# A change to a kernel

A Trainium2 kernel in Tile for eight cores. Each change is traced through the code before it is run; then its result is given, and at the end why.

## The inputs

From the reference program:

~~~python
kernel_name = 'mk_adj_ffn_d1_adj_r2_81d2a6'
~~~

The reference program's inputs, by name, type and shape, before any split over the cores:

~~~text
x: bfloat16 [2048, 512]
adj: bfloat16 [2048, 2048]
L0_gnn_W_q: bfloat16 [512, 512]
L0_gnn_b_q: bfloat16 [512]
L0_gnn_W_k: bfloat16 [512, 512]
L0_gnn_b_k: bfloat16 [512]
L0_gnn_W_v: bfloat16 [512, 512]
L0_gnn_b_v: bfloat16 [512]
L0_ffn_Wr: bfloat16 [512, 8]
L0_ffn_Wg_s: bfloat16 [512, 1024]
L0_ffn_Wu_s: bfloat16 [512, 1024]
L0_ffn_Wd_s: bfloat16 [1024, 512]
L0_ffn_Wg: bfloat16 [8, 512, 1024]
L0_ffn_Wu: bfloat16 [8, 512, 1024]
L0_ffn_Wd: bfloat16 [8, 1024, 512]
~~~

## The kernel

This version passes the check below.

~~~python
import concourse.bass as bass
from concourse import mybir
from concourse.masks import make_identity
BF = mybir.dt.bfloat16
F32 = mybir.dt.float32
U32 = mybir.dt.uint32
ALU = mybir.AluOpType
AF = mybir.ActivationFunctionType
AX = mybir.AxisListType
GROUPS = [list(range(8))]
C = 96
NEG = 10000.0
def input_shard_spec():
    return {
        "x": (("core_a", "core_b", "hbm"), None),
        "adj": (("core_a", "core_b", "hbm"), None),
    }
def gather(tc, out, src):
    with tc.collective(replica_groups=GROUPS, shared_outs=[out], sems=1) as cc:
        (recv,) = cc.sems
        inc = cc.remote_dma_broadcast_einops(out, src, remote_sem=recv, repeat="R p f -> S p R f")
        cc.wait_inc(recv, inc, acquire=[out])
def alltoall(tc, out, src):
    with tc.collective(replica_groups=GROUPS, shared_outs=[out], sems=1) as cc:
        (recv,) = cc.sems
        inc = cc.remote_dma_broadcast_einops(out, src, remote_sem=recv, rearrange="R p S f -> S p R f")
        cc.wait_inc(recv, inc, acquire=[out])
def kernel(tc, ins, outs):
    nc = tc.nc
    x, adj = ins["x"], ins["adj"]
    out = outs[0]
    pid = nc.sync.partition_id()
    with tc.sbuf_pool(name="sb", bufs=1) as sb, tc.sbuf_pool(name="wk", bufs=2) as wk, \
            tc.psum_pool(name="ps", bufs=6) as psp, tc.psum_pool(name="psy", bufs=1) as psy:
        def ps(shape, dt=F32):
            return psp.tile(shape, dt, name="ps", tag="mm")
        xs = sb.tile([128, 2, 512], BF, name="xs")
        nc.sync.dma_start(out=xs[:], in_=x[:, :].rearrange("(n p) d -> p n d", p=128))
        wq = sb.tile([128, 4, 512], BF, name="wq")
        wkk = sb.tile([128, 4, 512], BF, name="wkk")
        nc.scalar.dma_start(out=wq[:], in_=ins["L0_gnn_W_q"][:, :].rearrange("(n p) d -> p n d", p=128))
        nc.sync.dma_start(out=wkk[:], in_=ins["L0_gnn_W_k"][:, :].rearrange("(n p) d -> p n d", p=128))
        bq = sb.tile([128, 4], BF, name="bq")
        bk = sb.tile([128, 4], BF, name="bk")
        bvb = sb.tile([128, 512], BF, name="bvb")
        nc.scalar.dma_start(out=bq[:], in_=ins["L0_gnn_b_q"][:].rearrange("(n p) -> p n", p=128))
        nc.scalar.dma_start(out=bk[:], in_=ins["L0_gnn_b_k"][:].rearrange("(n p) -> p n", p=128))
        nc.scalar.dma_start(out=bvb[:], in_=ins["L0_gnn_b_v"][:].unsqueeze(0).to_broadcast((128, 512)))
        wr = sb.tile([128, 4, 8], BF, name="wr")
        nc.scalar.dma_start(out=wr[:], in_=ins["L0_ffn_Wr"][:, :].rearrange("(n p) e -> p n e", p=128))
        adjs = sb.tile([128, 2, 2048], BF, name="adjs", tag="adjs")
        nc.sync.dma_start(out=adjs[:], in_=adj[:, :].rearrange("(n p) d -> p n d", p=128))
        wv = sb.tile([128, 4, 512], BF, name="wv")
        nc.sync.dma_start(out=wv[:], in_=ins["L0_gnn_W_v"][:, :].rearrange("(n p) d -> p n d", p=128))
        ident = sb.tile([128, 128], BF, name="ident")
        make_identity(nc, ident[:])
        ltri = sb.tile([128, 128], BF, name="ltri")
        nc.gpsimd.memset(ltri[:], 1.0)
        nc.gpsimd.affine_select(out=ltri[:], in_=ltri[:], pattern=[[1, 128]], compare_op=ALU.is_gt, fill=0.0, base=0, channel_multiplier=-1)
        ones = sb.tile([128, 128], BF, name="ones")
        nc.gpsimd.memset(ones[:], 1.0)
        iota1 = sb.tile([128, C], BF, name="iota1")
        nc.gpsimd.iota(iota1[:], pattern=[[1, C]], base=1, channel_multiplier=0, allow_small_or_imprecise_dtypes=True)
        iota8 = sb.tile([128, 8], F32, name="iota8")
        nc.gpsimd.iota(iota8[:], pattern=[[1, 8]], base=0, channel_multiplier=0, allow_small_or_imprecise_dtypes=True)
        mhalf = sb.tile([128, 2], F32, name="mhalf")
        nc.gpsimd.memset(mhalf[:], -0.5)
        def layernorm(src, dst, nm):
            st = sb.tile([128, 2, 6], F32, name="st" + nm)
            mv = sb.tile([128, 2, 2], F32, name="mv" + nm)
            rs = sb.tile([128, 2], F32, name="rs" + nm)
            for i in range(2):
                nc.vector.bn_stats(out=st[:, i], in_=src[:, i])
                nc.vector.bn_aggr(out=mv[:, i], in_=st[:, i])
            nc.gpsimd.tensor_scalar(out=rs[:], in0=mv[:, :, 1], scalar1=1e-5, scalar2=None, op0=ALU.add)
            nc.gpsimd.tensor_tensor(out=rs[:], in0=rs[:], in1=mhalf[:], op=ALU.pow)
            for i in range(2):
                nc.vector.tensor_scalar(out=dst[:, i], in0=src[:, i], scalar1=mv[:, i, 0:1], scalar2=rs[:, i:i + 1], op0=ALU.subtract, op1=ALU.mult)
        def transpose_own(src, dst):
            for i in range(2):
                pt = ps([128, 4, 128], BF)
                for c in range(4):
                    nc.tensor.transpose(pt[:, c], src[:, i, 128 * c:128 * c + 128], ident[:])
                (nc.vector.tensor_copy if i == 0 else nc.scalar.copy)(out=dst[:, :, 128 * i:128 * i + 128], in_=pt[:])
        xn = sb.tile([128, 2, 512], BF, name="xn")
        layernorm(xs, xn, "a")
        xnt = sb.tile([128, 4, 256], BF, name="xnt")
        transpose_own(xn, xnt)
        xnt_all = sb.tile([128, 8, 4, 256], BF, name="xnt_all", tag="xnta")
        gather(tc, xnt_all[:].rearrange("p r c t -> p r (c t)"), xnt[:].rearrange("p c t -> p (c t)"))
        xn_all = sb.tile([128, 8, 2, 512], BF, name="xn_all", tag="big")
        gather(tc, xn_all[:].rearrange("p r c t -> p r (c t)"), xn[:].rearrange("p c t -> p (c t)"))
        m = sb.tile([128, 4, 512], BF, name="m")
        for c in range(4):
            p = ps([128, 512])
            for o in range(4):
                nc.tensor.matmul(p[:], lhsT=wq[:, o, 128 * c:128 * c + 128], rhs=wkk[:, o], start=o == 0, stop=o == 3)
            nc.scalar.copy(out=m[:, c], in_=p[:])
        KS = -1.0 / (512.0 ** 0.5) / NEG
        vps = ps([128, 8])
        for c in range(4):
            for o in range(4):
                nc.tensor.matmul(vps[:, c:c + 1], lhsT=wkk[:, o, 128 * c:128 * c + 128], rhs=bq[:, o:o + 1], start=o == 0, stop=o == 3)
        for c in range(4):
            for o in range(4):
                nc.tensor.matmul(vps[:, 4 + c:5 + c], lhsT=wq[:, o, 128 * c:128 * c + 128], rhs=bk[:, o:o + 1], start=o == 0, stop=o == 3)
        gb = sb.tile([128, 4], F32, name="gb")
        wc = sb.tile([128, 4], BF, name="wc")
        nc.vector.tensor_copy(out=gb[:], in_=vps[:, 0:4])
        nc.vector.tensor_copy(out=wc[:], in_=vps[:, 4:8])
        bqb = sb.tile([128, 4, 128], BF, name="bqb")
        nc.vector.tensor_copy(out=bqb[:], in_=bq[:].unsqueeze(2).to_broadcast((128, 4, 128)))
        cps = ps([128, 2])
        for i in range(2):
            for c in range(4):
                nc.tensor.matmul(cps[:, i:i + 1], lhsT=xnt[:, c, 128 * i:128 * i + 128], rhs=wc[:, c:c + 1], start=c == 0, stop=False)
            for c in range(4):
                nc.tensor.matmul(cps[:, i:i + 1], lhsT=bqb[:, c], rhs=bk[:, c:c + 1], start=False, stop=c == 3)
        cb = sb.tile([128, 2], F32, name="cb")
        nc.vector.tensor_scalar(out=cb[:], in0=cps[:], scalar1=KS, scalar2=None, op0=ALU.mult)
        gt = sb.tile([128, 4, 256], BF, name="gt")
        for c in range(4):
            p = ps([128, 256])
            for k in range(4):
                nc.tensor.matmul(p[:], lhsT=m[:, k, 128 * c:128 * c + 128], rhs=xnt[:, k], start=k == 0, stop=k == 3)
            nc.vector.tensor_scalar(out=gt[:, c], in0=p[:], scalar1=gb[:, c:c + 1], scalar2=KS, op0=ALU.add, op1=ALU.mult)
        wvt = sb.tile([128, 4, 512], BF, name="wvt")
        for o in range(4):
            pt = ps([128, 4, 128], BF)
            for c in range(4):
                nc.tensor.transpose(pt[:, c], wv[:, o, 128 * c:128 * c + 128], ident[:])
            nc.scalar.copy(out=wvt[:, :, 128 * o:128 * o + 128], in_=pt[:])
        x1 = sb.tile([128, 2, 512], F32, name="x1")
        at = sb.tile([128, 16, 256], BF, name="at", tag="at")
        ssum = sb.tile([128, 2], F32, name="ssum")
        rsum = sb.tile([128, 2], F32, name="rsum")
        for i in range(2):
            t = sb.tile([128, 2048], F32, name="t%d" % i)
            mm4 = sb.tile([128, 4], F32, name="mm4%d" % i)
            mn = sb.tile([128, 1], F32, name="mn%d" % i)
            for r in range(4):
                p = ps([128, 512])
                for c in range(4):
                    nc.tensor.matmul(p[:], lhsT=gt[:, c, 128 * i:128 * i + 128], rhs=xnt_all[:, 2 * r:2 * r + 2, c, :], start=c == 0, stop=c == 3)
                sl = slice(512 * r, 512 * r + 512)
                nc.vector.scalar_tensor_tensor(out=t[:, sl], in0=p[:], scalar=cb[:, i:i + 1], in1=adjs[:, i, sl], op0=ALU.add, op1=ALU.mult)
                nc.vector.scalar_tensor_tensor(out=t[:, sl], in0=t[:, sl], scalar=0.0, in1=t[:, sl], op0=ALU.is_equal, op1=ALU.add)
                nc.vector.tensor_reduce(out=mm4[:, r:r + 1], in_=t[:, sl], axis=AX.X, op=ALU.min)
            nc.vector.tensor_reduce(out=mn[:], in_=mm4[:], axis=AX.X, op=ALU.min)
            nc.vector.tensor_scalar(out=mn[:], in0=mn[:], scalar1=NEG, scalar2=None, op0=ALU.mult)
            pe = sb.tile([128, 2048], BF, name="pe%d" % i)
            nc.scalar.activation(out=pe[:], in_=t[:], func=AF.Exp, bias=mn[:], scale=-NEG, accum_out=ssum[:, i:i + 1])
            nc.vector.reciprocal(out=rsum[:, i:i + 1], in_=ssum[:, i:i + 1])
            for g in range(4):
                pt = ps([128, 4, 128], BF)
                for k in range(4):
                    kk = 4 * g + k
                    nc.tensor.transpose(pt[:, k], pe[:, 128 * kk:128 * kk + 128], ident[:])
                (nc.vector.tensor_copy if g % 2 == 0 else nc.scalar.copy)(out=at[:, 4 * g:4 * g + 4, 128 * i:128 * i + 128], in_=pt[:])
        ptt = sb.tile([128, 4, 256], BF, name="ptt")
        for c in range(4):
            p = ps([128, 256])
            for k in range(16):
                nc.tensor.matmul(p[:], lhsT=xn_all[:, k // 2, k % 2, 128 * c:128 * c + 128], rhs=at[:, k], start=k == 0, stop=k == 15)
            (nc.vector.tensor_copy if c % 2 == 0 else nc.scalar.copy)(out=ptt[:, c], in_=p[:])
        o1 = sb.tile([128, 2, 512], F32, name="o1")
        for i in range(2):
            p = ps([128, 512])
            for c in range(4):
                nc.tensor.matmul(p[:], lhsT=ptt[:, c, 128 * i:128 * i + 128], rhs=wvt[:, c], start=c == 0, stop=c == 3)
            nc.vector.scalar_tensor_tensor(out=o1[:, i], in0=p[:], scalar=rsum[:, i:i + 1], in1=bvb[:], op0=ALU.mult, op1=ALU.add)
            nc.vector.scalar_tensor_tensor(out=x1[:, i], in0=o1[:, i], scalar=0.0, in1=xs[:, i], op0=ALU.max, op1=ALU.add)
        wg = sb.tile([128, 4, 1024], BF, name="wg")
        wu = sb.tile([128, 4, 1024], BF, name="wu")
        wd = sb.tile([128, 8, 512], BF, name="wd")
        wgs = sb.tile([128, 4, 1024], BF, name="wgs")
        wus = sb.tile([128, 4, 1024], BF, name="wus")
        wds = sb.tile([128, 8, 512], BF, name="wds")
        nc.sync.dma_start(out=wgs[:], in_=ins["L0_ffn_Wg_s"][:, :].rearrange("(n p) f -> p n f", p=128))
        nc.sync.dma_start(out=wus[:], in_=ins["L0_ffn_Wu_s"][:, :].rearrange("(n p) f -> p n f", p=128))
        nc.sync.dma_start(out=wds[:], in_=ins["L0_ffn_Wd_s"][:, :].rearrange("(n p) f -> p n f", p=128))
        for wt, nm in ((wg, "L0_ffn_Wg"), (wu, "L0_ffn_Wu"), (wd, "L0_ffn_Wd")):
            nc.sync.dma_start(out=wt[:], in_=ins[nm][bass.ds(pid, 1), :, :].rearrange("e (n p) f -> p (e n) f", p=128))
        h = sb.tile([128, 2, 512], BF, name="h")
        layernorm(x1, h, "b")
        ht = sb.tile([128, 4, 256], BF, name="ht")
        transpose_own(h, ht)
        lps = ps([128, 2, 8])
        for i in range(2):
            for c in range(4):
                nc.tensor.matmul(lps[:, i], lhsT=ht[:, c, 128 * i:128 * i + 128], rhs=wr[:, c], start=c == 0, stop=c == 3)
        lg = sb.tile([128, 2, 8], F32, name="lg")
        nc.vector.tensor_copy(out=lg[:], in_=lps[:])
        top = sb.tile([128, 2, 8], F32, name="top")
        idx = sb.tile([128, 2, 8], U32, name="idx")
        idf = sb.tile([128, 2, 2], F32, name="idf")
        nm1 = sb.tile([128, 2], F32, name="nm1")
        es = sb.tile([128, 2, 8], F32, name="es")
        sm = sb.tile([128, 2], F32, name="sm")
        oh1 = sb.tile([128, 2, 8], F32, name="oh1")
        oh2 = sb.tile([128, 2, 8], F32, name="oh2")
        sel = sb.tile([128, 2, 8], BF, name="sel")
        for i in range(2):
            nc.vector.max_with_indices(top[:, i], idx[:, i], lg[:, i])
        nc.vector.tensor_copy(out=idf[:], in_=idx[:, :, 0:2])
        nc.vector.tensor_scalar(out=nm1[:], in0=top[:, :, 0], scalar1=-1.0, scalar2=None, op0=ALU.mult)
        for i in range(2):
            nc.vector.tensor_scalar(out=oh1[:, i], in0=iota8[:], scalar1=idf[:, i, 0:1], scalar2=None, op0=ALU.is_equal)
            nc.vector.tensor_scalar(out=oh2[:, i], in0=iota8[:], scalar1=idf[:, i, 1:2], scalar2=None, op0=ALU.is_equal)
            nc.scalar.activation(out=es[:, i], in_=top[:, i], func=AF.Exp, bias=nm1[:, i:i + 1], accum_out=sm[:, i:i + 1])
        nc.vector.tensor_tensor(out=sel[:], in0=oh1[:], in1=oh2[:], op=ALU.add)
        pps = ps([128, 2, 8])
        nc.tensor.matmul(pps[:, 0], lhsT=ltri[:], rhs=sel[:, 0], start=True, stop=True)
        nc.tensor.matmul(pps[:, 1], lhsT=ltri[:], rhs=sel[:, 1], start=True, stop=False)
        nc.tensor.matmul(pps[:, 1], lhsT=ones[:], rhs=sel[:, 0], start=False, stop=True)
        pm = sb.tile([128, 2, 8], F32, name="pm")
        nc.vector.scalar_tensor_tensor(out=pm[:], in0=pps[:], scalar=1.0, in1=sel[:], op0=ALU.add, op1=ALU.mult)
        dsp = sb.tile([128, 2, 8, C], BF, name="dsp")
        for i in range(2):
            for e in range(8):
                nc.vector.tensor_scalar(out=dsp[:, i, e], in0=iota1[:], scalar1=pm[:, i, e:e + 1], scalar2=None, op0=ALU.is_equal)
        xd = sb.tile([128, 8, 4, C], BF, name="xd")
        for c in range(4):
            for g in range(2):
                p = ps([128, 4, C])
                for i in range(2):
                    nc.tensor.matmul(p[:], lhsT=h[:, i, 128 * c:128 * c + 128], rhs=dsp[:, i, 4 * g:4 * g + 4, :], start=i == 0, stop=i == 1)
                (nc.vector.tensor_copy if g == 0 else nc.scalar.copy)(out=xd[:, 4 * g:4 * g + 4, c, :], in_=p[:])
        xr = sb.tile([128, 8, 4, C], BF, name="xr")
        alltoall(tc, xr[:].rearrange("p r c t -> p r (c t)"), xd[:].rearrange("p r c t -> p r (c t)"))
        rS = sb.tile([128, 2], F32, name="rS")
        dd = sb.tile([128, 2], F32, name="dd")
        w1 = sb.tile([128, 2], F32, name="w1")
        w2 = sb.tile([128, 2], F32, name="w2")
        nc.vector.reciprocal(out=rS[:], in_=sm[:])
        nc.vector.scalar_tensor_tensor(out=dd[:], in0=es[:, :, 1], scalar=-1.0, in1=rS[:], op0=ALU.add, op1=ALU.mult)
        nc.scalar.activation(out=w2[:], in_=dd[:], func=AF.Exp)
        nc.vector.tensor_scalar(out=w1[:], in0=w2[:], scalar1=1.0, scalar2=None, op0=ALU.add)
        nc.vector.reciprocal(out=w1[:], in_=w1[:])
        nc.vector.tensor_tensor(out=w2[:], in0=w2[:], in1=w1[:], op=ALU.mult)
        wf = sb.tile([128, 2, 8], F32, name="wf")
        for i in range(2):
            nc.vector.tensor_scalar(out=wf[:, i], in0=oh1[:, i], scalar1=w1[:, i:i + 1], scalar2=None, op0=ALU.mult)
            nc.vector.scalar_tensor_tensor(out=wf[:, i], in0=oh2[:, i], scalar=w2[:, i:i + 1], in1=wf[:, i], op0=ALU.mult, op1=ALU.add)
        yp = [psy.tile([128, 512], F32, name="y%d" % i) for i in range(2)]
        acts = sb.tile([128, 8, 256], BF, name="acts")
        for f in range(8):
            pg, pu = ps([128, 256]), ps([128, 256])
            for c in range(4):
                nc.tensor.matmul(pg[:], lhsT=wgs[:, c, 128 * f:128 * f + 128], rhs=ht[:, c], start=c == 0, stop=c == 3)
            for c in range(4):
                nc.tensor.matmul(pu[:], lhsT=wus[:, c, 128 * f:128 * f + 128], rhs=ht[:, c], start=c == 0, stop=c == 3)
            sg = wk.tile([128, 256], BF, name="sgs")
            nc.scalar.activation(out=sg[:], in_=pg[:], func=AF.Silu)
            nc.vector.tensor_tensor(out=acts[:, f], in0=pu[:], in1=sg[:], op=ALU.mult)
        for i in range(2):
            for f in range(8):
                nc.tensor.matmul(yp[i][:], lhsT=acts[:, f, 128 * i:128 * i + 128], rhs=wds[:, f], start=f == 0, stop=False)
        dwt = sb.tile([C, 2, 8, 128], BF, name="dwt")
        for i in range(2):
            dw = sb.tile([128, 8, C], BF, name="dw%d" % i)
            for e in range(8):
                nc.vector.tensor_scalar(out=dw[:, e], in0=iota1[:], scalar1=pm[:, i, e:e + 1], scalar2=wf[:, i, e:e + 1], op0=ALU.is_equal, op1=ALU.mult)
            pt = ps([C, 8, 128], BF)
            for e in range(8):
                nc.tensor.transpose(pt[:, e], dw[:, e], ident[:])
            nc.vector.tensor_copy(out=dwt[:, i], in_=pt[:])
        act = sb.tile([128, 8, 8, C], BF, name="act", tag="xnta")
        eo = sb.tile([C, 8, 512], BF, name="eo", tag="adjs")
        for g in range(2):
            for f in range(8):
                pg, pu = ps([128, 4, C]), ps([128, 4, C])
                for c in range(4):
                    nc.tensor.matmul(pg[:], lhsT=wg[:, c, 128 * f:128 * f + 128], rhs=xr[:, 4 * g:4 * g + 4, c, :], start=c == 0, stop=c == 3)
                for c in range(4):
                    nc.tensor.matmul(pu[:], lhsT=wu[:, c, 128 * f:128 * f + 128], rhs=xr[:, 4 * g:4 * g + 4, c, :], start=c == 0, stop=c == 3)
                sg = wk.tile([128, 4, C], BF, name="sge")
                nc.scalar.activation(out=sg[:], in_=pg[:], func=AF.Silu)
                nc.vector.tensor_tensor(out=act[:, f, 4 * g:4 * g + 4, :], in0=pu[:], in1=sg[:], op=ALU.mult)
            for s in range(4 * g, 4 * g + 4):
                p = ps([C, 512])
                for f in range(8):
                    nc.tensor.matmul(p[:], lhsT=act[:, f, s, :], rhs=wd[:, f], start=f == 0, stop=f == 7)
                (nc.vector.tensor_copy if s % 2 == 0 else nc.scalar.copy)(out=eo[:, s], in_=p[:])
        er = sb.tile([C, 8, 512], BF, name="er", tag="at")
        alltoall(tc, er[:], eo[:])
        yo = sb.tile([128, 2, 512], BF, name="yo")
        for i in range(2):
            for e in range(8):
                nc.tensor.matmul(yp[i][:], lhsT=dwt[:, i, e], rhs=er[:, e], start=False, stop=e == 7)
            nc.vector.tensor_tensor(out=yo[:, i], in0=yp[i][:], in1=x1[:, i], op=ALU.add)
        ya = sb.tile([128, 8, 1024], BF, name="ya", tag="big")
        gather(tc, ya[:], yo[:].rearrange("p n d -> p (n d)"))
        nc.sync.dma_start(out=out[:, :].rearrange("(r n p) d -> p (r n) d", p=128, n=2), in_=ya[:].rearrange("p r (n d) -> p (r n) d", n=2))
~~~

## The check

Each version is built for the chip and then run in the instruction-level simulator with its race detector on. The run must end, and the outputs must be finite and agree with the reference within bounds. A version can fail by a data race, a semaphore race, a deadlock, NaN or inf, wrong values, a read of memory that it has not written, or a refusal by the build. The simulator fills memory that was never written with NaN and refuses most reads of bytes that still belong to an earlier tile. Tile gives a tile its slot at its first write; tiles of one tag take their slots in the order in which the code first writes them, while other ready work may be reordered; a deadlock over slots is found when the kernel is built.

## Change 1, to the kernel above

~~~diff
--- before.py
+++ after.py
@@ -4,11 +4,14 @@
 BF = mybir.dt.bfloat16
 F32 = mybir.dt.float32
 U32 = mybir.dt.uint32
+I32 = mybir.dt.int32
+ET = mybir.EngineType
 ALU = mybir.AluOpType
 AF = mybir.ActivationFunctionType
 AX = mybir.AxisListType
 GROUPS = [list(range(8))]
-C = 96
+C = 128
+PAY = 4 * C + 16
 NEG = 10000.0
 def input_shard_spec():
     return {
@@ -36,8 +39,8 @@
             return psp.tile(shape, dt, name="ps", tag="mm")
         xs = sb.tile([128, 2, 512], BF, name="xs")
         nc.sync.dma_start(out=xs[:], in_=x[:, :].rearrange("(n p) d -> p n d", p=128))
-        wq = sb.tile([128, 4, 512], BF, name="wq")
-        wkk = sb.tile([128, 4, 512], BF, name="wkk")
+        wq = sb.tile([128, 4, 512], BF, name="wq", tag="wq")
+        wkk = sb.tile([128, 4, 512], BF, name="wkk", tag="wkk")
         nc.scalar.dma_start(out=wq[:], in_=ins["L0_gnn_W_q"][:, :].rearrange("(n p) d -> p n d", p=128))
         nc.sync.dma_start(out=wkk[:], in_=ins["L0_gnn_W_k"][:, :].rearrange("(n p) d -> p n d", p=128))
         bq = sb.tile([128, 4], BF, name="bq")
@@ -63,34 +66,36 @@
         nc.gpsimd.iota(iota1[:], pattern=[[1, C]], base=1, channel_multiplier=0, allow_small_or_imprecise_dtypes=True)
         iota8 = sb.tile([128, 8], F32, name="iota8")
         nc.gpsimd.iota(iota8[:], pattern=[[1, 8]], base=0, channel_multiplier=0, allow_small_or_imprecise_dtypes=True)
-        mhalf = sb.tile([128, 2], F32, name="mhalf")
+        mhalf = sb.tile([128, 1], F32, name="mhalf")
         nc.gpsimd.memset(mhalf[:], -0.5)
         def layernorm(src, dst, nm):
-            st = sb.tile([128, 2, 6], F32, name="st" + nm)
-            mv = sb.tile([128, 2, 2], F32, name="mv" + nm)
-            rs = sb.tile([128, 2], F32, name="rs" + nm)
-            for i in range(2):
-                nc.vector.bn_stats(out=st[:, i], in_=src[:, i])
-                nc.vector.bn_aggr(out=mv[:, i], in_=st[:, i])
-            nc.gpsimd.tensor_scalar(out=rs[:], in0=mv[:, :, 1], scalar1=1e-5, scalar2=None, op0=ALU.add)
+            st = sb.tile([128, 6], F32, name="st" + nm)
+            mv = sb.tile([128, 2], F32, name="mv" + nm)
+            rs = sb.tile([128, 1], F32, name="rs" + nm)
+            nc.vector.bn_stats(out=st[:], in_=src)
+            nc.vector.bn_aggr(out=mv[:], in_=st[:])
+            nc.gpsimd.tensor_scalar(out=rs[:], in0=mv[:, 1:2], scalar1=1e-5, scalar2=None, op0=ALU.add)
             nc.gpsimd.tensor_tensor(out=rs[:], in0=rs[:], in1=mhalf[:], op=ALU.pow)
-            for i in range(2):
-                nc.vector.tensor_scalar(out=dst[:, i], in0=src[:, i], scalar1=mv[:, i, 0:1], scalar2=rs[:, i:i + 1], op0=ALU.subtract, op1=ALU.mult)
-        def transpose_own(src, dst):
-            for i in range(2):
-                pt = ps([128, 4, 128], BF)
-                for c in range(4):
-                    nc.tensor.transpose(pt[:, c], src[:, i, 128 * c:128 * c + 128], ident[:])
-                (nc.vector.tensor_copy if i == 0 else nc.scalar.copy)(out=dst[:, :, 128 * i:128 * i + 128], in_=pt[:])
+            nc.vector.tensor_scalar(out=dst, in0=src, scalar1=mv[:, 0:1], scalar2=rs[:], op0=ALU.subtract, op1=ALU.mult)
+        def transpose_tile(src, dst, copy):
+            pt = ps([128, 4, 128], BF)
+            for c in range(4):
+                nc.tensor.transpose(pt[:, c], src[:, 128 * c:128 * c + 128], ident[:])
+            copy(out=dst, in_=pt[:])
+        def after(inst, dep):
+            tc.add_manual_dep(inst.ins, dep.ins.name, mybir.DependencyInfo(mybir.DependencyClass.Sync, mybir.DependencyReason.DATA), reason="order")
+        def follow(inst, dep):
+            tc.add_manual_dep(inst.ins, dep.ins.name, mybir.DependencyInfo(mybir.DependencyClass.NoSync, mybir.DependencyReason.DATA), reason="order")
         xn = sb.tile([128, 2, 512], BF, name="xn")
-        layernorm(xs, xn, "a")
-        xnt = sb.tile([128, 4, 256], BF, name="xnt")
-        transpose_own(xn, xnt)
-        xnt_all = sb.tile([128, 8, 4, 256], BF, name="xnt_all", tag="xnta")
-        gather(tc, xnt_all[:].rearrange("p r c t -> p r (c t)"), xnt[:].rearrange("p c t -> p (c t)"))
+        xnt = sb.tile([128, 2, 4, 128], BF, name="xnt")
+        xnt_all = [sb.tile([128, 8, 4, 128], BF, name="xnt_all%d" % j, tag="xa%d" % j) for j in range(2)]
+        for j in range(2):
+            layernorm(xs[:, j], xn[:, j], "a%d" % j)
+            transpose_tile(xn[:, j], xnt[:, j], nc.vector.tensor_copy if j == 0 else nc.scalar.copy)
+            gather(tc, xnt_all[j][:].rearrange("p r c t -> p r (c t)"), xnt[:, j].rearrange("p c t -> p (c t)"))
         xn_all = sb.tile([128, 8, 2, 512], BF, name="xn_all", tag="big")
         gather(tc, xn_all[:].rearrange("p r c t -> p r (c t)"), xn[:].rearrange("p c t -> p (c t)"))
-        m = sb.tile([128, 4, 512], BF, name="m")
+        m = sb.tile([128, 4, 512], BF, name="m", tag="m")
         for c in range(4):
             p = ps([128, 512])
             for o in range(4):
@@ -113,182 +118,235 @@
         cps = ps([128, 2])
         for i in range(2):
             for c in range(4):
-                nc.tensor.matmul(cps[:, i:i + 1], lhsT=xnt[:, c, 128 * i:128 * i + 128], rhs=wc[:, c:c + 1], start=c == 0, stop=False)
+                nc.tensor.matmul(cps[:, i:i + 1], lhsT=xnt[:, i, c], rhs=wc[:, c:c + 1], start=c == 0, stop=False)
             for c in range(4):
                 nc.tensor.matmul(cps[:, i:i + 1], lhsT=bqb[:, c], rhs=bk[:, c:c + 1], start=False, stop=c == 3)
         cb = sb.tile([128, 2], F32, name="cb")
         nc.vector.tensor_scalar(out=cb[:], in0=cps[:], scalar1=KS, scalar2=None, op0=ALU.mult)
-        gt = sb.tile([128, 4, 256], BF, name="gt")
+        gt = sb.tile([128, 4, 2, 128], BF, name="gt")
         for c in range(4):
-            p = ps([128, 256])
+            p = ps([128, 2, 128])
             for k in range(4):
-                nc.tensor.matmul(p[:], lhsT=m[:, k, 128 * c:128 * c + 128], rhs=xnt[:, k], start=k == 0, stop=k == 3)
+                nc.tensor.matmul(p[:], lhsT=m[:, k, 128 * c:128 * c + 128], rhs=xnt[:, :, k], start=k == 0, stop=k == 3)
             nc.vector.tensor_scalar(out=gt[:, c], in0=p[:], scalar1=gb[:, c:c + 1], scalar2=KS, op0=ALU.add, op1=ALU.mult)
         wvt = sb.tile([128, 4, 512], BF, name="wvt")
         for o in range(4):
-            pt = ps([128, 4, 128], BF)
-            for c in range(4):
-                nc.tensor.transpose(pt[:, c], wv[:, o, 128 * c:128 * c + 128], ident[:])
-            nc.scalar.copy(out=wvt[:, :, 128 * o:128 * o + 128], in_=pt[:])
+            transpose_tile(wv[:, o], wvt[:, :, 128 * o:128 * o + 128], nc.scalar.copy)
+        yp = [psy.tile([128, 512], F32, name="y%d" % i) for i in range(2)]
         x1 = sb.tile([128, 2, 512], F32, name="x1")
-        at = sb.tile([128, 16, 256], BF, name="at", tag="at")
-        ssum = sb.tile([128, 2], F32, name="ssum")
-        rsum = sb.tile([128, 2], F32, name="rsum")
-        for i in range(2):
-            t = sb.tile([128, 2048], F32, name="t%d" % i)
+        h = sb.tile([128, 2, 512], BF, name="h")
+        ht = sb.tile([128, 2, 4, 128], BF, name="ht")
+        xr, wf, pm, dsp = [], [], [], []
+        gate = None
+        adjv = adjs[:].rearrange("p i (r j t) -> p i j r t", r=8, j=2)
+        def attention(i):
+            nonlocal gate
+            zt = sb.tile([128, 4, 512], BF, name="zt%d" % i, tag="zp%d" % i)
+            u = sb.tile([128, 4, 512], BF, name="u%d" % i)
             mm4 = sb.tile([128, 4], F32, name="mm4%d" % i)
             mn = sb.tile([128, 1], F32, name="mn%d" % i)
-            for r in range(4):
-                p = ps([128, 512])
+            for q in range(4):
+                j, g = q // 2, q % 2
+                p = ps([128, 4, 128])
                 for c in range(4):
-                    nc.tensor.matmul(p[:], lhsT=gt[:, c, 128 * i:128 * i + 128], rhs=xnt_all[:, 2 * r:2 * r + 2, c, :], start=c == 0, stop=c == 3)
-                sl = slice(512 * r, 512 * r + 512)
-                nc.vector.scalar_tensor_tensor(out=t[:, sl], in0=p[:], scalar=cb[:, i:i + 1], in1=adjs[:, i, sl], op0=ALU.add, op1=ALU.mult)
-                nc.vector.scalar_tensor_tensor(out=t[:, sl], in0=t[:, sl], scalar=0.0, in1=t[:, sl], op0=ALU.is_equal, op1=ALU.add)
-                nc.vector.tensor_reduce(out=mm4[:, r:r + 1], in_=t[:, sl], axis=AX.X, op=ALU.min)
+                    mm = nc.tensor.matmul(p[:], lhsT=gt[:, c, i], rhs=xnt_all[j][:, 4 * g:4 * g + 4, c, :], start=c == 0, stop=c == 3)
+                    if gate is None:
+                        gate = mm
+                nc.scalar.activation(out=zt[:, q], in_=p[:].rearrange("p a b -> p (a b)"), func=AF.Identity, bias=cb[:, i:i + 1])
+                tv = u[:, q].rearrange("p (a b) -> p a b", a=4)
+                nc.vector.tensor_tensor(out=tv, in0=zt[:, q].rearrange("p (a b) -> p a b", a=4), in1=adjv[:, i, j, 4 * g:4 * g + 4], op=ALU.mult)
+                nc.vector.tensor_scalar(out=zt[:, q], in0=u[:, q], scalar1=0.0, scalar2=None, op0=ALU.is_equal)
+                nc.vector.tensor_tensor_reduce(out=u[:, q], in0=u[:, q], in1=zt[:, q], scale=1.0, scalar=3e38, op0=ALU.add, op1=ALU.min, accum_out=mm4[:, q:q + 1])
             nc.vector.tensor_reduce(out=mn[:], in_=mm4[:], axis=AX.X, op=ALU.min)
             nc.vector.tensor_scalar(out=mn[:], in0=mn[:], scalar1=NEG, scalar2=None, op0=ALU.mult)
-            pe = sb.tile([128, 2048], BF, name="pe%d" % i)
-            nc.scalar.activation(out=pe[:], in_=t[:], func=AF.Exp, bias=mn[:], scale=-NEG, accum_out=ssum[:, i:i + 1])
-            nc.vector.reciprocal(out=rsum[:, i:i + 1], in_=ssum[:, i:i + 1])
-            for g in range(4):
-                pt = ps([128, 4, 128], BF)
-                for k in range(4):
-                    kk = 4 * g + k
-                    nc.tensor.transpose(pt[:, k], pe[:, 128 * kk:128 * kk + 128], ident[:])
-                (nc.vector.tensor_copy if g % 2 == 0 else nc.scalar.copy)(out=at[:, 4 * g:4 * g + 4, 128 * i:128 * i + 128], in_=pt[:])
-        ptt = sb.tile([128, 4, 256], BF, name="ptt")
-        for c in range(4):
-            p = ps([128, 256])
-            for k in range(16):
-                nc.tensor.matmul(p[:], lhsT=xn_all[:, k // 2, k % 2, 128 * c:128 * c + 128], rhs=at[:, k], start=k == 0, stop=k == 15)
-            (nc.vector.tensor_copy if c % 2 == 0 else nc.scalar.copy)(out=ptt[:, c], in_=p[:])
-        o1 = sb.tile([128, 2, 512], F32, name="o1")
-        for i in range(2):
+            pe = sb.tile([128, 16, 128], BF, name="pe%d" % i, tag="zp%d" % i)
+            ss2 = sb.tile([128, 2], F32, name="ss2%d" % i)
+            rsum = sb.tile([128, 1], F32, name="rsum%d" % i)
+            at = sb.tile([128, 16, 128], BF, name="at%d" % i)
+            for b in range(2):
+                nc.scalar.activation(out=pe[:, 8 * b:8 * b + 8].rearrange("p a b -> p (a b)"), in_=u[:, 2 * b:2 * b + 2].rearrange("p a b -> p (a b)"), func=AF.Exp, bias=mn[:], scale=-NEG, accum_out=ss2[:, b:b + 1])
+                for g in range(2):
+                    pt = ps([128, 4, 128], BF)
+                    for k in range(4):
+                        nc.tensor.transpose(pt[:, k], pe[:, 8 * b + 4 * g + k], ident[:])
+                    (nc.vector.tensor_copy if g == 0 else nc.scalar.copy)(out=at[:, 8 * b + 4 * g:8 * b + 4 * g + 4], in_=pt[:])
+            nc.vector.tensor_tensor(out=rsum[:], in0=ss2[:, 0:1], in1=ss2[:, 1:2], op=ALU.add)
+            nc.vector.reciprocal(out=rsum[:], in_=rsum[:])
+            ptt = sb.tile([128, 4, 128], BF, name="ptt%d" % i)
+            p = ps([128, 4, 128])
+            for c in range(4):
+                for k in range(16):
+                    nc.tensor.matmul(p[:, c], lhsT=xn_all[:, k % 8, k // 8, 128 * c:128 * c + 128], rhs=at[:, k], start=k == 0, stop=k == 15)
+            nc.vector.tensor_copy(out=ptt[:], in_=p[:])
+            o1 = sb.tile([128, 512], F32, name="o1%d" % i)
             p = ps([128, 512])
             for c in range(4):
-                nc.tensor.matmul(p[:], lhsT=ptt[:, c, 128 * i:128 * i + 128], rhs=wvt[:, c], start=c == 0, stop=c == 3)
-            nc.vector.scalar_tensor_tensor(out=o1[:, i], in0=p[:], scalar=rsum[:, i:i + 1], in1=bvb[:], op0=ALU.mult, op1=ALU.add)
-            nc.vector.scalar_tensor_tensor(out=x1[:, i], in0=o1[:, i], scalar=0.0, in1=xs[:, i], op0=ALU.max, op1=ALU.add)
+                nc.tensor.matmul(p[:], lhsT=ptt[:, c], rhs=wvt[:, c], start=c == 0, stop=c == 3)
+            nc.vector.scalar_tensor_tensor(out=o1[:], in0=p[:], scalar=rsum[:], in1=bvb[:], op0=ALU.mult, op1=ALU.add)
+            nc.vector.scalar_tensor_tensor(out=x1[:, i], in0=o1[:], scalar=0.0, in1=xs[:, i], op0=ALU.max, op1=ALU.add)
+        def route(i):
+            n = str(i)
+            layernorm(x1[:, i], h[:, i], "b" + n)
+            transpose_tile(h[:, i], ht[:, i], nc.vector.tensor_copy)
+            lps = ps([128, 8])
+            for c in range(4):
+                nc.tensor.matmul(lps[:], lhsT=ht[:, i, c], rhs=wr[:, c], start=c == 0, stop=c == 3)
+            lg = sb.tile([128, 8], F32, name="lg" + n)
+            nc.vector.tensor_copy(out=lg[:], in_=lps[:])
+            top = sb.tile([128, 8], F32, name="top" + n)
+            idx = sb.tile([128, 8], U32, name="idx" + n)
+            idf = sb.tile([128, 2], F32, name="idf" + n)
+            oh1 = sb.tile([128, 8], F32, name="oh1" + n)
+            oh2 = sb.tile([128, 8], F32, name="oh2" + n)
+            sel = sb.tile([128, 8], BF, name="sel" + n)
+            nc.vector.max_with_indices(top[:], idx[:], lg[:])
+            nc.vector.tensor_copy(out=idf[:], in_=idx[:, 0:2])
+            nc.vector.tensor_scalar(out=oh1[:], in0=iota8[:], scalar1=idf[:, 0:1], scalar2=None, op0=ALU.is_equal)
+            nc.vector.tensor_scalar(out=oh2[:], in0=iota8[:], scalar1=idf[:, 1:2], scalar2=None, op0=ALU.is_equal)
+            nc.vector.tensor_tensor(out=sel[:], in0=oh1[:], in1=oh2[:], op=ALU.add)
+            pps = ps([128, 16])
+            nc.tensor.matmul(pps[:, 0:8], lhsT=ltri[:], rhs=sel[:], start=True, stop=True)
+            nc.tensor.matmul(pps[:, 8:16], lhsT=ones[:], rhs=sel[:], start=True, stop=True)
+            pmi = sb.tile([128, 8], F32, name="pm" + n)
+            nc.vector.scalar_tensor_tensor(out=pmi[:], in0=pps[:, 0:8], scalar=1.0, in1=sel[:], op0=ALU.add, op1=ALU.mult)
+            d = sb.tile([128, 8, C], BF, name="dsp" + n)
+            for g in range(2):
+                nc.vector.tensor_tensor(out=d[:, 4 * g:4 * g + 4], in0=iota1[:].unsqueeze(1).to_broadcast((128, 4, C)), in1=pmi[:, 4 * g:4 * g + 4].unsqueeze(2).to_broadcast((128, 4, C)), op=ALU.is_equal)
+            xd = sb.tile([128, 8, PAY], BF, name="xd" + n, tag="xd")
+            nc.gpsimd.memset(xd[:, :, 4 * C:], 0.0)
+            nc.vector.tensor_copy(out=xd[:, :, 4 * C:4 * C + 1], in_=pps[:, 8:16].unsqueeze(2))
+            for g in range(2):
+                for c in range(4):
+                    p = ps([128, 4, C])
+                    nc.tensor.matmul(p[:], lhsT=h[:, i, 128 * c:128 * c + 128], rhs=d[:, 4 * g:4 * g + 4], start=True, stop=True)
+                    (nc.vector.tensor_copy if c % 2 == 0 else nc.scalar.copy)(out=xd[:, 4 * g:4 * g + 4, C * c:C * c + C], in_=p[:])
+            x = sb.tile([128, 8, PAY], BF, name="xr" + n)
+            alltoall(tc, x[:], xd[:])
+            sm = sb.tile([128, 1], F32, name="sm" + n)
+            nm1 = sb.tile([128, 1], F32, name="nm1" + n)
+            es = sb.tile([128, 8], F32, name="es" + n)
+            nc.vector.tensor_scalar(out=nm1[:], in0=top[:, 0:1], scalar1=-1.0, scalar2=None, op0=ALU.mult)
+            nc.scalar.activation(out=es[:], in_=top[:], func=AF.Exp, bias=nm1[:], accum_out=sm[:])
+            w1 = sb.tile([128, 1], F32, name="w1" + n)
+            w2 = sb.tile([128, 1], F32, name="w2" + n)
+            nc.vector.reciprocal(out=sm[:], in_=sm[:])
+            nc.vector.scalar_tensor_tensor(out=w1[:], in0=es[:, 1:2], scalar=-1.0, in1=sm[:], op0=ALU.add, op1=ALU.mult)
+            nc.scalar.activation(out=w2[:], in_=w1[:], func=AF.Exp)
+            nc.vector.tensor_scalar(out=w1[:], in0=w2[:], scalar1=1.0, scalar2=None, op0=ALU.add)
+            nc.vector.reciprocal(out=w1[:], in_=w1[:])
+            nc.vector.tensor_tensor(out=w2[:], in0=w2[:], in1=w1[:], op=ALU.mult)
+            w = sb.tile([128, 8], F32, name="wf" + n)
+            nc.vector.tensor_scalar(out=w[:], in0=oh1[:], scalar1=w1[:], scalar2=None, op0=ALU.mult)
+            nc.vector.scalar_tensor_tensor(out=w[:], in0=oh2[:], scalar=w2[:], in1=w[:], op0=ALU.mult, op1=ALU.add)
+            xr.append(x)
+            wf.append(w)
+            dsp.append(d)
         wg = sb.tile([128, 4, 1024], BF, name="wg")
         wu = sb.tile([128, 4, 1024], BF, name="wu")
         wd = sb.tile([128, 8, 512], BF, name="wd")
         wgs = sb.tile([128, 4, 1024], BF, name="wgs")
         wus = sb.tile([128, 4, 1024], BF, name="wus")
         wds = sb.tile([128, 8, 512], BF, name="wds")
-        nc.sync.dma_start(out=wgs[:], in_=ins["L0_ffn_Wg_s"][:, :].rearrange("(n p) f -> p n f", p=128))
-        nc.sync.dma_start(out=wus[:], in_=ins["L0_ffn_Wu_s"][:, :].rearrange("(n p) f -> p n f", p=128))
-        nc.sync.dma_start(out=wds[:], in_=ins["L0_ffn_Wd_s"][:, :].rearrange("(n p) f -> p n f", p=128))
+        sge = [sb.tile([128, 4, C], BF, name="sge%d" % k) for k in range(3)]
+        for t in sge:
+            nc.gpsimd.memset(t[:], 0.0)
+        attention(0)
+        for wt, nm in ((wgs, "L0_ffn_Wg_s"), (wus, "L0_ffn_Wu_s"), (wds, "L0_ffn_Wd_s")):
+            v = ins[nm][:, :].rearrange("(n p) f -> p n f", p=128)
+            n = wt.shape[1] // 2
+            for b in range(2):
+                after(nc.sync.dma_start(out=wt[:, n * b:n * b + n], in_=v[:, n * b:n * b + n]), gate)
         for wt, nm in ((wg, "L0_ffn_Wg"), (wu, "L0_ffn_Wu"), (wd, "L0_ffn_Wd")):
-            nc.sync.dma_start(out=wt[:], in_=ins[nm][bass.ds(pid, 1), :, :].rearrange("e (n p) f -> p (e n) f", p=128))
-        h = sb.tile([128, 2, 512], BF, name="h")
-        layernorm(x1, h, "b")
-        ht = sb.tile([128, 4, 256], BF, name="ht")
-        transpose_own(h, ht)
-        lps = ps([128, 2, 8])
-        for i in range(2):
-            for c in range(4):
-                nc.tensor.matmul(lps[:, i], lhsT=ht[:, c, 128 * i:128 * i + 128], rhs=wr[:, c], start=c == 0, stop=c == 3)
-        lg = sb.tile([128, 2, 8], F32, name="lg")
-        nc.vector.tensor_copy(out=lg[:], in_=lps[:])
-        top = sb.tile([128, 2, 8], F32, name="top")
-        idx = sb.tile([128, 2, 8], U32, name="idx")
-        idf = sb.tile([128, 2, 2], F32, name="idf")
-        nm1 = sb.tile([128, 2], F32, name="nm1")
-        es = sb.tile([128, 2, 8], F32, name="es")
-        sm = sb.tile([128, 2], F32, name="sm")
-        oh1 = sb.tile([128, 2, 8], F32, name="oh1")
-        oh2 = sb.tile([128, 2, 8], F32, name="oh2")
-        sel = sb.tile([128, 2, 8], BF, name="sel")
-        for i in range(2):
-            nc.vector.max_with_indices(top[:, i], idx[:, i], lg[:, i])
-        nc.vector.tensor_copy(out=idf[:], in_=idx[:, :, 0:2])
-        nc.vector.tensor_scalar(out=nm1[:], in0=top[:, :, 0], scalar1=-1.0, scalar2=None, op0=ALU.mult)
-        for i in range(2):
-            nc.vector.tensor_scalar(out=oh1[:, i], in0=iota8[:], scalar1=idf[:, i, 0:1], scalar2=None, op0=ALU.is_equal)
-            nc.vector.tensor_scalar(out=oh2[:, i], in0=iota8[:], scalar1=idf[:, i, 1:2], scalar2=None, op0=ALU.is_equal)
-            nc.scalar.activation(out=es[:, i], in_=top[:, i], func=AF.Exp, bias=nm1[:, i:i + 1], accum_out=sm[:, i:i + 1])
-        nc.vector.tensor_tensor(out=sel[:], in0=oh1[:], in1=oh2[:], op=ALU.add)
-        pps = ps([128, 2, 8])
-        nc.tensor.matmul(pps[:, 0], lhsT=ltri[:], rhs=sel[:, 0], start=True, stop=True)
-        nc.tensor.matmul(pps[:, 1], lhsT=ltri[:], rhs=sel[:, 1], start=True, stop=False)
-        nc.tensor.matmul(pps[:, 1], lhsT=ones[:], rhs=sel[:, 0], start=False, stop=True)
-        pm = sb.tile([128, 2, 8], F32, name="pm")
-        nc.vector.scalar_tensor_tensor(out=pm[:], in0=pps[:], scalar=1.0, in1=sel[:], op0=ALU.add, op1=ALU.mult)
-        dsp = sb.tile([128, 2, 8, C], BF, name="dsp")
-        for i in range(2):
-            for e in range(8):
-                nc.vector.tensor_scalar(out=dsp[:, i, e], in0=iota1[:], scalar1=pm[:, i, e:e + 1], scalar2=None, op0=ALU.is_equal)
-        xd = sb.tile([128, 8, 4, C], BF, name="xd")
-        for c in range(4):
-            for g in range(2):
-                p = ps([128, 4, C])
-                for i in range(2):
-                    nc.tensor.matmul(p[:], lhsT=h[:, i, 128 * c:128 * c + 128], rhs=dsp[:, i, 4 * g:4 * g + 4, :], start=i == 0, stop=i == 1)
-                (nc.vector.tensor_copy if g == 0 else nc.scalar.copy)(out=xd[:, 4 * g:4 * g + 4, c, :], in_=p[:])
-        xr = sb.tile([128, 8, 4, C], BF, name="xr")
-        alltoall(tc, xr[:].rearrange("p r c t -> p r (c t)"), xd[:].rearrange("p r c t -> p r (c t)"))
-        rS = sb.tile([128, 2], F32, name="rS")
-        dd = sb.tile([128, 2], F32, name="dd")
-        w1 = sb.tile([128, 2], F32, name="w1")
-        w2 = sb.tile([128, 2], F32, name="w2")
-        nc.vector.reciprocal(out=rS[:], in_=sm[:])
-        nc.vector.scalar_tensor_tensor(out=dd[:], in0=es[:, :, 1], scalar=-1.0, in1=rS[:], op0=ALU.add, op1=ALU.mult)
-        nc.scalar.activation(out=w2[:], in_=dd[:], func=AF.Exp)
-        nc.vector.tensor_scalar(out=w1[:], in0=w2[:], scalar1=1.0, scalar2=None, op0=ALU.add)
-        nc.vector.reciprocal(out=w1[:], in_=w1[:])
-        nc.vector.tensor_tensor(out=w2[:], in0=w2[:], in1=w1[:], op=ALU.mult)
-        wf = sb.tile([128, 2, 8], F32, name="wf")
-        for i in range(2):
-            nc.vector.tensor_scalar(out=wf[:, i], in0=oh1[:, i], scalar1=w1[:, i:i + 1], scalar2=None, op0=ALU.mult)
-            nc.vector.scalar_tensor_tensor(out=wf[:, i], in0=oh2[:, i], scalar=w2[:, i:i + 1], in1=wf[:, i], op0=ALU.mult, op1=ALU.add)
-        yp = [psy.tile([128, 512], F32, name="y%d" % i) for i in range(2)]
-        acts = sb.tile([128, 8, 256], BF, name="acts")
-        for f in range(8):
-            pg, pu = ps([128, 256]), ps([128, 256])
-            for c in range(4):
-                nc.tensor.matmul(pg[:], lhsT=wgs[:, c, 128 * f:128 * f + 128], rhs=ht[:, c], start=c == 0, stop=c == 3)
-            for c in range(4):
-                nc.tensor.matmul(pu[:], lhsT=wus[:, c, 128 * f:128 * f + 128], rhs=ht[:, c], start=c == 0, stop=c == 3)
-            sg = wk.tile([128, 256], BF, name="sgs")
-            nc.scalar.activation(out=sg[:], in_=pg[:], func=AF.Silu)
-            nc.vector.tensor_tensor(out=acts[:, f], in0=pu[:], in1=sg[:], op=ALU.mult)
-        for i in range(2):
+            v = ins[nm][bass.ds(pid, 1), :, :].rearrange("e (n p) f -> p (e n) f", p=128)
+            n = wt.shape[1] // 2
+            for b in range(2):
+                after(nc.sync.dma_start(out=wt[:, n * b:n * b + n], in_=v[:, n * b:n * b + n]), gate)
+        route(0)
+        attention(1)
+        route(1)
+        def shared(i):
+            acts = sb.tile([128, 8, 128], BF, name="acts%d" % i)
             for f in range(8):
-                nc.tensor.matmul(yp[i][:], lhsT=acts[:, f, 128 * i:128 * i + 128], rhs=wds[:, f], start=f == 0, stop=False)
-        dwt = sb.tile([C, 2, 8, 128], BF, name="dwt")
-        for i in range(2):
-            dw = sb.tile([128, 8, C], BF, name="dw%d" % i)
-            for e in range(8):
-                nc.vector.tensor_scalar(out=dw[:, e], in0=iota1[:], scalar1=pm[:, i, e:e + 1], scalar2=wf[:, i, e:e + 1], op0=ALU.is_equal, op1=ALU.mult)
+                p = ps([128, 2, 128])
+                for b, w in enumerate((wgs, wus)):
+                    for c in range(4):
+                        nc.tensor.matmul(p[:, b], lhsT=w[:, c, 128 * f:128 * f + 128], rhs=ht[:, i, c], start=c == 0, stop=c == 3)
+                sg = wk.tile([128, 128], BF, name="sgs")
+                nc.scalar.activation(out=sg[:], in_=p[:, 0], func=AF.Silu)
+                nc.vector.tensor_tensor(out=acts[:, f], in0=p[:, 1], in1=sg[:], op=ALU.mult)
+            for f in range(8):
+                nc.tensor.matmul(yp[i][:], lhsT=acts[:, f], rhs=wds[:, f], start=f == 0, stop=False)
+        def combine_weights(i):
+            dw = sb.tile([128, 8, C], BF, name="dw%d" % i, tag="wq")
+            dwt = sb.tile([C, 8, 128], BF, name="dwt%d" % i, tag=("wkk", "m")[i])
+            nc.vector.tensor_tensor(out=dw[:], in0=dsp[i][:], in1=wf[i][:].unsqueeze(2).to_broadcast((128, 8, C)), op=ALU.mult)
             pt = ps([C, 8, 128], BF)
             for e in range(8):
                 nc.tensor.transpose(pt[:, e], dw[:, e], ident[:])
-            nc.vector.tensor_copy(out=dwt[:, i], in_=pt[:])
-        act = sb.tile([128, 8, 8, C], BF, name="act", tag="xnta")
-        eo = sb.tile([C, 8, 512], BF, name="eo", tag="adjs")
-        for g in range(2):
-            for f in range(8):
-                pg, pu = ps([128, 4, C]), ps([128, 4, C])
+            nc.vector.tensor_copy(out=dwt[:], in_=pt[:])
+            return dwt
+        def expert(i):
+            x = xr[i]
+            nm = sb.tile([1, 2], F32, name="nm%d" % i)
+            nmi = sb.tile([1, 2], I32, name="nmi%d" % i)
+            nc.vector.tensor_reduce(out=nm[:], in_=x[0:1, :, 4 * C].rearrange("p (g s) -> p g s", g=2), axis=AX.X, op=ALU.max)
+            nc.vector.tensor_scalar(out=nmi[:], in0=nm[:], scalar1=1.0, scalar2=None, op0=ALU.max)
+            rx, rp, ra = [], [], []
+            mvp, mva = [], []
+            for g in range(2):
+                n = nc.values_load(nmi[0:1, g:g + 1], engines=(ET.PE, ET.Activation), min_val=1, max_val=C)
+                rx.append(nc.tensor.shape_register(4 * i + 2 * g))
+                rp.append(nc.tensor.shape_register(4 * i + 2 * g + 1))
+                ra.append(nc.scalar.shape_register(2 * i + g))
+                mvp.append(nc.tensor.move_shape([rx[g], rp[g]], [[(1, n), (PAY, 4)], [(1, n), (C, 4)]]))
+                mva.append(nc.scalar.move_shape([ra[g]], [[(1, n), (C, 4)]]))
+            eot = sb.tile([128, 4, 8, C], BF, name="eot%d" % i, tag="adjs")
+            nc.gpsimd.memset(eot[:], 0.0)
+            act = sb.tile([128, 8, 8, C], BF, name="act%d" % i, tag="big")
+            k = 0
+            for g in range(2):
+                for f in range(8):
+                    pg, pu = ps([128, 4, C]), ps([128, 4, C])
+                    for p, w in ((pg, wg), (pu, wu)):
+                        for c in range(4):
+                            mm = nc.tensor.matmul(p[:].shape_from_register(rp[g]), lhsT=w[:, c, 128 * f:128 * f + 128], rhs=x[:, 4 * g:4 * g + 4, C * c:C * c + C].shape_from_register(rx[g]), start=c == 0, stop=c == 3)
+                            follow(mm, mvp[g])
+                    sg = sge[k % 3]
+                    k += 1
+                    aa = nc.scalar.activation(out=sg[:].shape_from_register(ra[g]), in_=pg[:].shape_from_register(ra[g]), func=AF.Silu)
+                    follow(aa, mva[g])
+                    nc.vector.tensor_tensor(out=act[:, f, 4 * g:4 * g + 4], in0=pu[:], in1=sg[:], op=ALU.mult)
+            eo = sb.tile([128, 8, 512], BF, name="eo%d" % i, tag="eo")
+            for g in range(2):
                 for c in range(4):
-                    nc.tensor.matmul(pg[:], lhsT=wg[:, c, 128 * f:128 * f + 128], rhs=xr[:, 4 * g:4 * g + 4, c, :], start=c == 0, stop=c == 3)
-                for c in range(4):
-                    nc.tensor.matmul(pu[:], lhsT=wu[:, c, 128 * f:128 * f + 128], rhs=xr[:, 4 * g:4 * g + 4, c, :], start=c == 0, stop=c == 3)
-                sg = wk.tile([128, 4, C], BF, name="sge")
-                nc.scalar.activation(out=sg[:], in_=pg[:], func=AF.Silu)
-                nc.vector.tensor_tensor(out=act[:, f, 4 * g:4 * g + 4, :], in0=pu[:], in1=sg[:], op=ALU.mult)
-            for s in range(4 * g, 4 * g + 4):
-                p = ps([C, 512])
-                for f in range(8):
-                    nc.tensor.matmul(p[:], lhsT=act[:, f, s, :], rhs=wd[:, f], start=f == 0, stop=f == 7)
-                (nc.vector.tensor_copy if s % 2 == 0 else nc.scalar.copy)(out=eo[:, s], in_=p[:])
-        er = sb.tile([C, 8, 512], BF, name="er", tag="at")
-        alltoall(tc, er[:], eo[:])
-        yo = sb.tile([128, 2, 512], BF, name="yo")
-        for i in range(2):
+                    p = ps([128, 4, C])
+                    for f in range(8):
+                        mm = nc.tensor.matmul(p[:].shape_from_register(rp[g]), lhsT=wd[:, f, 128 * c:128 * c + 128], rhs=act[:, f, 4 * g:4 * g + 4].shape_from_register(rp[g]), start=f == 0, stop=f == 7)
+                        follow(mm, mvp[g])
+                    aa = nc.scalar.activation(out=eot[:, c, 4 * g:4 * g + 4].shape_from_register(ra[g]), in_=p[:].shape_from_register(ra[g]), func=AF.Copy)
+                    follow(aa, mva[g])
+                for b in range(2):
+                    pt = ps([128, 2, 4, 128], BF)
+                    for k2 in range(2):
+                        for c in range(4):
+                            nc.tensor.transpose(pt[:, k2, c], eot[:, c, 4 * g + 2 * b + k2], ident[:])
+                    (nc.vector.tensor_copy if b == 0 else nc.scalar.copy)(out=eo[:, 4 * g + 2 * b:4 * g + 2 * b + 2], in_=pt[:].rearrange("p a c t -> p a (c t)"))
+            er = sb.tile([128, 8, 512], BF, name="er%d" % i, tag="xa%d" % i)
+            alltoall(tc, er[:], eo[:])
+            return er
+        def finish(i, dwt, er):
             for e in range(8):
-                nc.tensor.matmul(yp[i][:], lhsT=dwt[:, i, e], rhs=er[:, e], start=False, stop=e == 7)
-            nc.vector.tensor_tensor(out=yo[:, i], in0=yp[i][:], in1=x1[:, i], op=ALU.add)
-        ya = sb.tile([128, 8, 1024], BF, name="ya", tag="big")
-        gather(tc, ya[:], yo[:].rearrange("p n d -> p (n d)"))
-        nc.sync.dma_start(out=out[:, :].rearrange("(r n p) d -> p (r n) d", p=128, n=2), in_=ya[:].rearrange("p r (n d) -> p (r n) d", n=2))
+                nc.tensor.matmul(yp[i][:], lhsT=dwt[:, e], rhs=er[:, e], start=False, stop=e == 7)
+            yo = sb.tile([128, 512], BF, name="yo%d" % i)
+            nc.vector.tensor_tensor(out=yo[:], in0=yp[i][:], in1=x1[:, i], op=ALU.add)
+            gather(tc, ya[i][:], yo[:])
+            nc.sync.dma_start(out=out[:, :].rearrange("(r n p) d -> p n r d", p=128, n=2)[:, i], in_=ya[i][:])
+        shared(0)
+        d0 = combine_weights(0)
+        e0 = expert(0)
+        shared(1)
+        d1 = combine_weights(1)
+        ya = [sb.tile([128, 8, 512], BF, name="ya%d" % i, tag=("wgs", "wus")[i]) for i in range(2)]
+        finish(0, d0, e0)
+        e1 = expert(1)
+        finish(1, d1, e1)
~~~

### Trace

1. The hunks, in order.
 - Header: adds `I32` and `ET`, sets `C = 128` and `PAY = 528`.
 - Tags `wq`, `wkk`, `m` are named so later tiles can reuse them. `mhalf` shrinks to [128,1].
 - `layernorm` and the transpose work on one 128-token tile. `after` and `follow` add manual edges.
 - `xnt` becomes [128,2,4,128]. Two gathers fill `xnt_all[0]` and `xnt_all[1]` under tags `xa0` and `xa1`.
 - `attention(i)` uses bf16 `zt` and `u`, with `pe` on the tag of `zt`.
 - `route(i)` sends per-tile dispatch plus a count column through tag `xd`.
 - Weight loads are split in halves behind `gate`.
 - `expert(i)` loads counts into registers and shortens matmuls and activations with shape registers. `act` is on `big`, `eot` on `adjs`, `er` on `xa0`/`xa1`.
 - `finish(i)` gathers into `ya`, on tags `wgs` and `wus`.

2. Key order in attention. Trip q=0 is j=0, g=0: cores 0..3, tile 0. Trip q=2 is j=1, g=0. Trip q=3 is j=1, cores 4..7. `adjv` splits column 256r+128j+t into `p i j r t`, so `adjv[:, i, j, 4 * g:4 * g + 4]` matches the moving operand. Block k of `pe` is 8j+r, and `xn_all[:, k % 8, k // 8, ...]` picks r and j. The orders agree.

3. Does bf16 `u` spoil the mask? An entry with adjacency 0 gives product 0, `is_equal` gives 1, and the sum is 1, so exp sees about -10000. Unmasked values are logits over 10000, and bf16 rounding is relative, so about 0.4% of a logit at most. `mm4` and `ss2` are F32. A common shift in the minimum cancels in `rsum`. No large value error follows.

4. PSUM in attention and shared. `p[:, c]` for c=0..3 starts four groups in one bank, but each finishes its 16 matmuls before the next start. The Trainium skill's PSUM page says a start clears bits and not data, so finished columns survive. `shared` treats `p[:, 0]` and `p[:, 1]` the same way. `yp[i]` has its own bank, opened with `start=f == 0` in `shared(i)` and only continued in `finish(i)`. Banks are 6 + 2 = 8.

5. Dispatch. A tile has 128 tokens, so a position is at most 128 and `C = 128` drops none. `pps[:, 8:16]` uses all-ones weights, so every partition holds the eight counts, exact in bf16. Columns 512..527 of `xd` are zeroed by GpSimd, then column 512 gets the count. Thus `x[0:1, :, 4 * C]` is written before its read. The maximum over four sources is at least 1 after `op0=ALU.max`.

6. Tag reuse. `er0` takes `xa0` after `attention(1)`, the last reader of `xnt_all`. `eot0` takes `adjs` after the same point. `act0` takes `big` after `xn_all` is last read. `dw0`, then `dw1`, follow `wq`. `ya[0]` takes `wgs` (8 KiB both) and is written in `finish(0)`, after `shared(1)`. `xd1` follows the send of `xd0`. All first writes come after the last reads in code order, so no slot cycle appears.

7. SBUF space, in bytes per partition. Large tiles up to `iota1` are 24 KiB; `xn`, `xnt`, `xa0`, `xa1`, `big`, `m` bring 64; `gt`, `bqb`, `wvt`, `x1`, `h`, `ht` bring 79; `zp`, `u`, `at`, `ptt`, `o1`, `dsp` bring 113. `xd` 8448 and two `xr` 16896 bring 137.75 KiB. Six weights 48, `sge` 3, `eo` 8, `acts` 4, `yo` 2, `sgs` 0.5 give 203.25 KiB = 208128. Some 59 small tiles at 32 bytes and `wr` at 64 add 1952, giving 210080. Against about 208 KiB that leaves about 2,700. Tight, but it fits on these numbers.

8. Shape registers. PE indices are 4i+2g and 4i+2g+1, so 0..7; Activation uses 0..3. None is reused, and `follow` keeps each user behind its `move_shape` on the same engine. `rx` carries steps (1,n),(528,4) for `x`; `rp` carries (1,n),(128,4) for PSUM and `act`; `ra` likewise for `sg`, `pg`, `eot`. The strides match the tiles.

9. What does each shortened write leave out? A tile's 128 tokens choose two of eight experts, a mean of 32 per expert. Suppose n=45 for g=0. For f=0, the matmuls into `pg` and `pu` write columns 0..44 of each of four 128-column blocks; columns 45..127 get nothing. The activation reads `pg` with `ra`, so only 0..44. It writes `sg` over 0..44, and the rest of `sg` is zero from `nc.gpsimd.memset(t[:], 0.0)`. Those reads are covered.

10. Next line: `nc.vector.tensor_tensor(out=act[:, f, 4 * g:4 * g + 4], in0=pu[:], in1=sg[:], op=ALU.mult)`. It has no shape register and reads all 512 fp32 columns of `pu`. Is something else writing columns 45..127 of `pu`? `pu` is a fresh `ps([128, 4, C])`; its only writers are the four `rp[g]` matmuls. No memset touches it. Those 83 columns per block still hold bytes of an earlier `mm` tile, such as a dispatch product. The zeros in `sg` make the product harmless arithmetic on finite data, and later readers of `act` stop at n, but the read itself occurs.

11. Is the same gap elsewhere? The transposes of `eot` read all C columns, and `nc.gpsimd.memset(eot[:], 0.0)` wrote them. The reads of `act` use `rp[g]`. The down-projection `p` is read with `ra[g]`. Only `pu[:]` reads past what was written. It recurs for all 16 (g,f) trips in both `expert` calls; only n=128 would cover it, which requires one expert to take a whole tile.

12. Weighing. Ordering, layout and tag reuse close; space is narrow, and whether the builder accepts these register operands rests on no printed line. The finding is the full-width `pu[:]` read in the first trip of `expert(0)`, which does not depend on schedule: with n below 128 it takes bytes of an earlier tile, which the check refuses. The forecast is a refused stale read in the simulator.

Verdict before the run: it reads memory that it has not written, or goes out of bounds (chance of passing: 27 in 100).

### Result

The version read memory that it had not written, or went out of bounds.

~~~text
concourse.bass_interp.WorkerFailure: Worker process crashed during simulation: 1 (exit code 1), 2 (exit code 1), 3 (exit code 1), 4 (exit code 1), 5 (exit code 1), 6 (exit code 1), 7 (exit code 1), 8 (exit code 1)
Worker 1 raised RuntimeError: Attempt to read data for psum tensor ps_1006 (id: 71) accessed memory that's potentially conflicting with
- ps_793 (line 39, id: 57)
- ps_875 (line 39, id: 65)
~~~

## Trying a fix

Step 10 found this fault. The refused psum tensor `ps_1006` is likely its `pu`, whose unwritten columns past n still belong to `ps_793` and `ps_875`, both from line 39. The repair reads `pu` only to n: Activation copies it through `ra[g]` into a zeroed SBUF tile.

~~~diff
--- before.py
+++ after.py
@@ -248,5 +248,5 @@
         wus = sb.tile([128, 4, 1024], BF, name="wus")
         wds = sb.tile([128, 8, 512], BF, name="wds")
-        sge = [sb.tile([128, 4, C], BF, name="sge%d" % k) for k in range(3)]
+        sge = [sb.tile([128, 4, C], BF, name="sge%d" % k) for k in range(4)]
         for t in sge:
             nc.gpsimd.memset(t[:], 0.0)
@@ -312,9 +312,11 @@
                             mm = nc.tensor.matmul(p[:].shape_from_register(rp[g]), lhsT=w[:, c, 128 * f:128 * f + 128], rhs=x[:, 4 * g:4 * g + 4, C * c:C * c + C].shape_from_register(rx[g]), start=c == 0, stop=c == 3)
                             follow(mm, mvp[g])
-                    sg = sge[k % 3]
+                    sg, su = sge[2 * (k % 2)], sge[2 * (k % 2) + 1]
                     k += 1
                     aa = nc.scalar.activation(out=sg[:].shape_from_register(ra[g]), in_=pg[:].shape_from_register(ra[g]), func=AF.Silu)
                     follow(aa, mva[g])
-                    nc.vector.tensor_tensor(out=act[:, f, 4 * g:4 * g + 4], in0=pu[:], in1=sg[:], op=ALU.mult)
+                    ab = nc.scalar.activation(out=su[:].shape_from_register(ra[g]), in_=pu[:].shape_from_register(ra[g]), func=AF.Copy)
+                    follow(ab, mva[g])
+                    nc.vector.tensor_tensor(out=act[:, f, 4 * g:4 * g + 4], in0=su[:], in1=sg[:], op=ALU.mult)
             eo = sb.tile([128, 8, 512], BF, name="eo%d" % i, tag="eo")
             for g in range(2):
~~~

Every PSUM read in `expert` now stops at n or covers a fully written tile, and the SBUF columns past n hold zeros or finite older results that no later read uses. The fourth `sge` tile adds 1024 bytes, leaving about 1,700 of the about 2,700 that step 7 counted. Rounding `pu` to bf16 is small. A second fault later in `expert` or `finish` may still be hidden, which is the main risk. Chance of passing: 77 in 100.

The patched version passed the check.

The run confirms that the full-width read of `pu` was the fault, and no second one showed; it does not cover a chip. The patch cures it. It gives up fp32 `pu` in the product and the third `sg` in rotation, and it adds one Activation copy to each trip. The forecast's "no later read uses" is false: `in0=su[:], in1=sg[:]` reads those columns, and the transposes read the tail of `eot`.

## Why change 1 failed

The rule comes from the task's check: it refuses most reads of bytes that still belong to an earlier tile, this `nc.vector.tensor_tensor` read of `pu[:]` among them, whatever is done with the value afterwards. In the passing kernel the same multiply was protected because the matmuls into `pu` were not shortened and wrote all C = 96 columns of each block.

By the code only the checker objects (not run on a chip): the tail of `act` is never used, because its reader is `act[:, f, 4 * g:4 * g + 4].shape_from_register(rp[g])`.

The trace in hindsight. Step 10 decided it, and step 11 cleared the other shortened reads. Recounted: 128 - 45 = 83 columns, 128 × 2 / 8 = 32 tokens per expert, and 203.25 KiB = 208128, plus 1952 = 210080, leaving about 2,700 of about 208 KiB. The value n=45 in step 9 was openly assumed. Step 12 left open whether the builder accepts the register operands, and step 7 found the space narrow; the simulator ran, so the build accepted both. The trace named no second fault, and the patched version passed to the end with matching outputs, so none stood behind the first for this check.

To carry over. When a change shortens the writes into a tile, as the runtime shape registers do here for the matmuls into PSUM, check that every reader of that tile stops where the writes stop, or that the remaining columns it reads were written under that same tile; multiplying by zero afterwards does not excuse the read to this check.
